# Expert-FFN piece loop: weight preparation redistributed across ScalarE, VectorE and TensorE, with new semaphores and wait order

A Trainium2 kernel in raw Bass, reviewed for correctness before it was run.

## The reference

~~~python
import numpy as np
import jax
import jax.numpy as jnp
def _softmax(x, axis=-1):
    return jax.nn.softmax(x, axis=axis)
def _gelu(x):
    return jax.nn.gelu(x, approximate=True)
def _silu(x):
    return jax.nn.silu(x)
def _sigmoid(x):
    return jax.nn.sigmoid(x)
def _layernorm(x, axis=-1, eps=1e-05):
    m = jnp.mean(x, axis=axis, keepdims=True)
    v = jnp.var(x, axis=axis, keepdims=True)
    return (x - m) / jnp.sqrt(v + eps)
def _scatter_add(tgt, idx, src, axis=0):
    return tgt.at[idx].add(src)
def _segment_sum(src, seg, n):
    return jax.ops.segment_sum(src, seg, n)
kernel_name = 'mk_metaformer_d1_conv_nhwc512_r4_04e763'
def setup_inputs(seed: int=0):
    np.random.seed(seed)
    _w = jnp.asarray
    def _rec_inputs():
        import jax
        import jax.numpy as jnp
        _gk = jax.random.key(seed)
        x = -0.0003957 + 1 * jax.random.normal(jax.random.fold_in(_gk, 1), (4, 32, 49, 128), jnp.float32)
        return x
    x = _rec_inputs()
    def _L0_conv_setup():
        import jax, jax.numpy as jnp
        import numpy as np
        ALPHA = 2.0
        V_TH = 1.0
        H = 8
        @jax.custom_vjp
        def atan_spike(x):
            return (x >= 0.0).astype(x.dtype)
        def _spike_fwd(x):
            return (atan_spike(x), x)
        def _spike_bwd(x, g):
            pi_half = jnp.asarray(np.pi / 2, x.dtype)
            grad = ALPHA / 2.0 / (1.0 + (pi_half * ALPHA * x) ** 2)
            return (g * grad,)
        atan_spike.defvjp(_spike_fwd, _spike_bwd)
        def lif(x_seq, w):
            sg = jax.nn.sigmoid(w)
            def step(v, x):
                h = v + (x - v) * sg
                s = atan_spike(h - V_TH)
                v_new = h * (1.0 - jax.lax.stop_gradient(s))
                return (v_new, s)
            v0 = jnp.zeros_like(x_seq[0])
            _, spikes = jax.lax.scan(step, v0, x_seq)
            return spikes
        key = jax.random.key(seed)
        ks = jax.random.split(key, 6)
        T, B, N, C = (4, 32, 49, 128)
        s = 0.02
        return {'x': jax.random.normal(ks[0], (T, B, N, C), dtype=jnp.float32), 'Wq': jax.random.normal(ks[1], (C, C), dtype=jnp.float32) * s, 'Wk': jax.random.normal(ks[2], (C, C), dtype=jnp.float32) * s, 'Wv': jax.random.normal(ks[3], (C, C), dtype=jnp.float32) * s, 'Wp': jax.random.normal(ks[4], (C, C), dtype=jnp.float32) * s, 'bp': jax.random.normal(ks[5], (C,), dtype=jnp.float32) * s, 'wq': jnp.zeros((), jnp.float32), 'wk': jnp.zeros((), jnp.float32), 'wv': jnp.zeros((), jnp.float32), 'wa': jnp.zeros((), jnp.float32), 'wp': jnp.zeros((), jnp.float32)}
    _L0_conv_all = _L0_conv_setup()
    _L0_conv_in = {k: v for k, v in _L0_conv_all.items() if k in ('Wq', 'Wk', 'Wv', 'Wp', 'bp', 'wq', 'wk', 'wv', 'wa', 'wp')}
    del _L0_conv_all
    def _L0_ffn_setup():
        import jax, jax.numpy as jnp
        import numpy as np
        B, L, D, H, E, K = (8, 2048, 128, 512, 8, 2)
        SCALE = 0.02
        key = jax.random.key(seed)
        ks = jax.random.split(key, 6)
        return {'x': jax.random.normal(ks[0], (B, L, D), dtype=jnp.float32), 'Wg': jax.random.normal(ks[1], (D, E), dtype=jnp.float32) * SCALE, 'W1': jax.random.normal(ks[2], (E, D, H), dtype=jnp.float32) * SCALE, 'b1': jax.random.normal(ks[3], (E, H), dtype=jnp.float32) * SCALE, 'W2': jax.random.normal(ks[4], (E, H, D), dtype=jnp.float32) * SCALE, 'b2': jax.random.normal(ks[5], (E, D), dtype=jnp.float32) * SCALE}
    _L0_ffn_all = _L0_ffn_setup()
    _L0_ffn_in = {k: v for k, v in _L0_ffn_all.items() if k in ('Wg', 'W1', 'b1', 'W2', 'b2')}
    del _L0_ffn_all
    return {'x': x, 'L0_conv_Wq': _L0_conv_in['Wq'], 'L0_conv_Wk': _L0_conv_in['Wk'], 'L0_conv_Wv': _L0_conv_in['Wv'], 'L0_conv_Wp': _L0_conv_in['Wp'], 'L0_conv_bp': _L0_conv_in['bp'], 'L0_conv_wq': _L0_conv_in['wq'], 'L0_conv_wk': _L0_conv_in['wk'], 'L0_conv_wv': _L0_conv_in['wv'], 'L0_conv_wa': _L0_conv_in['wa'], 'L0_conv_wp': _L0_conv_in['wp'], 'L0_ffn_Wg': _L0_ffn_in['Wg'], 'L0_ffn_W1': _L0_ffn_in['W1'], 'L0_ffn_b1': _L0_ffn_in['b1'], 'L0_ffn_W2': _L0_ffn_in['W2'], 'L0_ffn_b2': _L0_ffn_in['b2']}
def reference(x, L0_conv_Wq, L0_conv_Wk, L0_conv_Wv, L0_conv_Wp, L0_conv_bp, L0_conv_wq, L0_conv_wk, L0_conv_wv, L0_conv_wa, L0_conv_wp, L0_ffn_Wg, L0_ffn_W1, L0_ffn_b1, L0_ffn_W2, L0_ffn_b2):
    import jax
    import jax.numpy as jnp
    def _L0_conv_ref(x, Wq, Wk, Wv, Wp, bp, wq, wk, wv, wa, wp):
        import jax, jax.numpy as jnp
        import numpy as np
        ALPHA = 2.0
        V_TH = 1.0
        H = 8
        @jax.custom_vjp
        def atan_spike(x):
            return (x >= 0.0).astype(x.dtype)
        def _spike_fwd(x):
            return (atan_spike(x), x)
        def _spike_bwd(x, g):
            pi_half = jnp.asarray(np.pi / 2, x.dtype)
            grad = ALPHA / 2.0 / (1.0 + (pi_half * ALPHA * x) ** 2)
            return (g * grad,)
        atan_spike.defvjp(_spike_fwd, _spike_bwd)
        def lif(x_seq, w):
            sg = jax.nn.sigmoid(w)
            def step(v, x):
                h = v + (x - v) * sg
                s = atan_spike(h - V_TH)
                v_new = h * (1.0 - jax.lax.stop_gradient(s))
                return (v_new, s)
            v0 = jnp.zeros_like(x_seq[0])
            _, spikes = jax.lax.scan(step, v0, x_seq)
            return spikes
        T, B, N, C = x.shape
        d = C // H
        scale = d ** (-0.5)
        xf = x.reshape(T * B, N, C)
        def qkv(W, w_lif):
            y = lif(xf @ W.T, w_lif)
            return y.reshape(T, B, N, H, d).transpose(0, 1, 3, 2, 4)
        q = qkv(Wq, wq)
        k = qkv(Wk, wk)
        v = qkv(Wv, wv)
        attn = jnp.einsum('tbhnd,tbhmd->tbhnm', q, k) * scale
        y = jnp.einsum('tbhnm,tbhmd->tbhnd', attn, v)
        y = y.swapaxes(3, 4).reshape(T, B, N, C)
        y = lif(y, wa)
        out = lif(y.reshape(T * B, N, C) @ Wp.T + bp, wp)
        return out.reshape(T, B, N, C)
    def _L0_ffn_ref(x, Wg, W1, b1, W2, b2):
        import jax, jax.numpy as jnp
        import numpy as np
        B, L, D, H, E, K = (8, 2048, 128, 512, 8, 2)
        SCALE = 0.02
        b, l, d = x.shape
        xt = x.reshape(-1, d)
        T = xt.shape[0]
        gate = jax.nn.softmax(xt @ Wg, axis=-1)
        topv, topi = jax.lax.top_k(gate, K)
        topv = topv / (jnp.sum(topv, axis=-1, keepdims=True) + 1e-06)
        scores = jnp.zeros((T, E), dtype=xt.dtype).at[jnp.arange(T)[:, None], topi].set(topv)
        out = jnp.zeros_like(xt)
        for e in range(E):
            h = jax.nn.gelu(xt @ W1[e] + b1[e], approximate=False)
            ye = h @ W2[e] + b2[e]
            out = out + ye * scores[:, e:e + 1]
        return out.reshape(b, l, d)
    def _gn(v, G=32, eps=1e-05):
        B_, H_, W_, C_ = v.shape
        g = v.reshape(B_, H_, W_, G, C_ // G)
        m = jnp.mean(g, axis=(1, 2, 4), keepdims=True)
        s = jnp.var(g, axis=(1, 2, 4), keepdims=True)
        return ((g - m) / jnp.sqrt(s + eps)).reshape(v.shape)
    def _ln_c(v, eps=1e-06):
        m = jnp.mean(v, axis=-1, keepdims=True)
        s = jnp.var(v, axis=-1, keepdims=True)
        return (v - m) / jnp.sqrt(s + eps)
    def _ln_t(v, eps=1e-05):
        m = jnp.mean(v, axis=-1, keepdims=True)
        s = jnp.var(v, axis=-1, keepdims=True)
        return (v - m) / jnp.sqrt(s + eps)
    def _to_tokens(v):
        B_, H_, W_, C_ = v.shape
        return v.reshape(B_, H_ * W_, C_)
    def _from_tokens(t, like):
        return t.reshape(like.shape)
    x = x + _L0_conv_ref(_ln_c(x), L0_conv_Wq, L0_conv_Wk, L0_conv_Wv, L0_conv_Wp, L0_conv_bp, L0_conv_wq, L0_conv_wk, L0_conv_wv, L0_conv_wa, L0_conv_wp)
    t = _to_tokens(x)
    t = t + _L0_ffn_ref(_ln_t(t), L0_ffn_Wg, L0_ffn_W1, L0_ffn_b1, L0_ffn_W2, L0_ffn_b2)
    x = _from_tokens(t, x)
    return x
_drawn_inputs = setup_inputs
def setup_inputs(seed=0):
    import zlib
    import numpy as np
    out = dict(_drawn_inputs(seed))
    spreads = {}
    factors = {'L0_ffn_b1': 8.0, 'L0_ffn_b2': 3.868}
    for name, (base, spread) in spreads.items():
        noise = np.random.default_rng([zlib.crc32(name.encode()), seed]).standard_normal(out[name].shape)
        drawn = base * np.exp(spread * noise) if base else spread * noise
        out[name] = jnp.asarray(drawn.astype(out[name].dtype))
    for name, factor in factors.items():
        out[name] = (out[name] * factor).astype(out[name].dtype)
    return out
~~~

## The kernel before

This version passed the check below.

Parts that the change does not touch are left out, as marked.

~~~python
from contextlib import ExitStack
import concourse.bass as bass
from concourse import mybir
ALU = mybir.AluOpType
ACT = mybir.ActivationFunctionType
AX = mybir.AxisListType
F32 = mybir.dt.float32
BF16 = mybir.dt.bfloat16
F32R = mybir.dt.float32r
I32 = mybir.dt.int32
F16 = mybir.dt.float16
class Steps:
    def __init__(self, engine, semaphore):
        self.engine, self.semaphore, self.base, self.count = engine, semaphore, 0, 0
    def mark(self, instruction):
        instruction.then_inc(self.semaphore, 1)
        self.count += 1
        return self.count
    def wait(self, mark):
        self.engine.wait_ge(self.semaphore, self.base + mark)
def metaformer_block(nc, x, Wq, Wk, Wv, Wp, bp, lif_w, Wg, W1, b1, W2, b2, out):
    T, B, N, C = x.shape
    TB = T * B
    E, _, HID = W1.shape
    HB = HID // 128
    HEADS = 8
    D = C // HEADS
    NPAD = 64
    PAIRS = TB // 2
    LN1_EPS, LN2_EPS, GATE_EPS = 1e-6, 1e-5, 1e-6
    TOK = TB * N
    TILES = TOK // 128
    R = 7
    G = TILES // R
    SB = 8
    BLOCKS = TB // SB
    BC = SB * N
    LAG = 3
    Y_BEHIND = 2
    SLOTS = BLOCKS + LAG
    assert C == 128 and TB == 128 and HID % 128 == 0 and TOK % (128 * R) == 0 and N <= NPAD and BC <= 512
    W = R * 128
    GATE_CUTS = [0, 7, 15, 23, 30, 36, 39, 42, 45, TILES]
    GR = max(b - a for a, b in zip(GATE_CUTS, GATE_CUTS[1:]))
    BT = BLOCKS // T
    CHOOSE_FROM = 11
    YROWS = BC + -BC % 16
    MASK_AT, Y_AT = 3, 4
    RESIDUAL_AT, STATS_AT, NORM_AT, SPREAD_AT = 1, 2, 6, 13
    ROWS = 256
    SENDING = 3
    HALVES = ROWS // 128
    CAP = TOK + ROWS
    PIECES = 2 * TOK // ROWS + E - 1
    PIECES += -PIECES % 4
    PAYLOAD = C + 2
    SKIPPED = 2.0 ** 20
    COUNTS = -(-TOK // ROWS)
    assert 2 * TOK % ROWS == 0
    AHEAD = 2
    DEEP = 4
    assert PIECES % DEEP == 0
    x_v = x.rearrange("t b n c -> (t b n) c").rearrange("(k p) c -> p k c", p=128)
    out_v = out.rearrange("t b n c -> (t b n) c").rearrange("(k p) c -> p k c", p=128)
    GATED = list(zip(GATE_CUTS[:-1], GATE_CUTS[1:]))
    GATES = len(GATED)
# ... lines 67 to 79 left out
    END = max(norm2_slot.values()) + 3
# ... lines 81 to 99 left out
    ON_VECTOR = [(0, 0)]
    norm_order = [x for s in range(-1, END) for x in norms(s)]
    ON_SCALAR = [x for x in norm_order if x not in ON_VECTOR]
# ... lines 103 to 109 left out
    with ctx:
        def sb(name, shape, dt=F32):
            return ctx.enter_context(nc.sbuf_tensor(name, shape, dt))
        def sem(name):
            return ctx.enter_context(nc.semaphore(name))
        PS = ctx.enter_context(nc.psum_tensor("PS", [128, 8, 512], F32))
        RING, KVT_BANK, KV_BANK, Y_BANK, GATE_BANK, OUT_BANK = 0, 2, 3, 5, 6, 7
        X = sb("X", [128, TILES, C])
        XN = sb("XN", [128, R, C])
# ... lines 119 to 121 left out
        H = [H_all[:, i] for i in range(3)]
        U = sb("U", [128, 4, N])
        VV = sb("VV", [128, 4, N])
        OM = sb("OM", [128, 4, N])
        KVT = [sb(f"KVT{i}", [128, 2, 4, 128], BF16) for i in range(2)]
        KV = [sb(f"KV{i}", [128, 4, 2, 128], BF16) for i in range(2)]
        y_cols = [sb(f"y_cols{i}", [128, SB, N], F16) for i in range(2)]
        y_turned = [sb(f"y_turned{i}", [128, 1, YROWS], F16) for i in range(2)]
        HY = [sb(f"HY{i}", [128, BC]) for i in range(2)]
        VY = sb("VY", [128, BT, BC])
# ... lines 132 to 149 left out
        Wg_s = sb("Wg_s", [128, E])
        W2_s = sb("W2_s", [128, E, HB, C])
        b1r = sb("b1r", [E * HB, 128])
        b1c = sb("b1c", [128, E * HB])
        b2b = sb("b2b", [128, E, C])
        rank = sb("rank", [128, E])
        score = sb("score", [128, TILES, 2])
        XG = [sb(f"XG{i}", [128, GR, PAYLOAD]) for i in range(SENDING)]
        w1_high = [sb(f"w1_high{i}", [128, HID], F32R) for i in range(2)]
        w1_low = [sb(f"w1_low{i}", [128, HID], F32R) for i in range(2)]
        rows_high = [sb(f"rows_high{i}", [128, ROWS], F32R) for i in range(2)]
        rows_low = [sb(f"rows_low{i}", [128, ROWS], F32R) for i in range(2)]
        pad_rows = sb("pad_rows", [128, HALVES, PAYLOAD])
        twice_token = sb("twice_token", [128, TILES])
        gate = sb("gate", [128, 7, GR, E])
        gate1 = sb("gate1", [128, 6, GR])
        chosen = sb("chosen", [128, GR + 1, E], BF16)
        before = sb("before", [128, 128], BF16)
        all_ones = sb("all_ones", [128, 128], BF16)
        filled = sb("filled", [128, E])
        place = [sb(f"place{i}", [128, 2, GR], I32) for i in range(SENDING)]
        upto = sb("upto", [128, E, E])
        region = sb("region", [128, E])
        counts_at = sb("counts_at", [128, COUNTS])
        piece_no = sb("piece_no", [128, PIECES])
        count1 = sb("count1", [128, 5, E])
        piece_rank = sb("piece_rank", [128, PIECES])
        piece_f = sb("piece_f", [128, 2, PIECES])
        piece_expert = sb("piece_expert", [128, PIECES], I32)
        piece_start = sb("piece_start", [128, PIECES], I32)
        region_end = sb("region_end", [128, E], I32)
        rows_in = [sb(f"rows_in{i}", [128, HALVES, PAYLOAD]) for i in range(DEEP)]
        target = [sb(f"target{i}", [128, HALVES], I32) for i in range(DEEP)]
        lneps1 = sb("lneps1", [128, 1])
        lneps2 = sb("lneps2", [128, 1])
        hid = [sb(f"hid{i}", [128, HB, ROWS]) for i in range(2)]
        w2_now = [sb(f"w2_now{i}", [128, HB * C])[:] for i in range(2)]
        rows_out = [osp[:].bitcast(F32)[:, i * ROWS:(i + 1) * ROWS].rearrange("p (a c) -> p a c", a=HALVES)
                    for i in range(DEEP)]
        spare = VY[:].rearrange("p n b -> p (n b)")
        passed = spare[:, 0:2 * PIECES * E].rearrange("p (k j e) -> p k j e", k=2, e=E)
        tally = spare[:, 2 * PIECES * E:2 * PIECES * E + E * COUNTS].rearrange("p (e m) -> p e m", e=E)
        W1_s = H_all[:].rearrange("p i w s n -> p (i w s n)")[:, 0:E * HID].rearrange("p (e h) -> p e h", e=E)
        y_rows = nc.dram_tensor("y_rows", (BLOCKS * YROWS, C), F16, kind="Internal").ap()
        shares = ([xT[:, i * 2 * W:(i + 1) * 2 * W] for i in range(3)]
                  + [W1_s.rearrange("p e h -> p (e h)")[:, i * 2 * W:(i + 1) * 2 * W] for i in range(2)]
                  + [W2_s[:].rearrange("p e b c -> p (e b c)")[:, i * 2 * W:(i + 1) * 2 * W] for i in range(2)])
        shares = [a.rearrange("p (n k c) -> p n k c", k=2, c=C) for a in shares]
        by_expert = nc.dram_tensor("by_expert", (E * CAP + ROWS, PAYLOAD), F32, kind="Internal").ap()
        by_token = nc.dram_tensor("by_token", (2 * TOK, C), F32, kind="Internal").ap()
        by_token_v = by_token.rearrange("(n p k) c -> p n k c", p=128, k=2)
        x_in = [sem(f"x_in{g}") for g in range(G)]
        w_in = sem("w_in")
        ffn_in = sem("ffn_in")
        w1_in = sem("w1_in")
        consts = sem("consts")
        dve = sem("dve_step")
        actst = sem("act_step")
        pools = sem("pool_step")
        lw_exp = sem("lw_exp")
        sg_ready = sem("sg_ready")
        w_turned = sem("w_turned")
        w_ready = sem("w_ready")
        wp_split = sem("wp_split")
        var_ready = sem("var_ready")
        std_ready = sem("std_ready")
        rstd_ready = sem("rstd_ready")
        shift_ready = sem("shift_ready")
        token_ready = sem("token_ready")
        xn_ready = sem("xn_ready")
        xt_turned = sem("xt_turned")
        ring_done = sem("ring_done")
        ring_copied = sem("ring_copied")
        block_done = sem("block_done")
        kvt_turned = sem("kvt_turned")
        kvt_copied = sem("kvt_copied")
        kv_done = sem("kv_done")
        kv_masked = sem("kv_masked")
        y_done = sem("y_done")
        y_copied = sem("y_copied")
        no_rows_set = sem("no_rows_set")
        rows_padded = sem("rows_padded")
        y_out = [sem(f"y_out{i}") for i in range(2)]
        y_back = [sem(f"y_back{i}") for i in range(2)]
        y_scaled = sem("y_scaled")
        hy_used = sem("hy_used")
        ysp_ready = sem("ysp_ready")
        osp_ready = sem("osp_ready")
        osp_turned = sem("osp_turned")
        res_added = sem("res_added")
        logits_done = sem("logits_done")
        gate_in = sem("gate_in")
        gate_exp = sem("gate_exp")
        logits_used = sem("logits_used")
        chosen_ready = sem("chosen_ready")
        first_ready = sem("first_ready")
        filled_ready = sem("filled_ready")
        ranked = sem("ranked")
        place_ready = sem("place_ready")
        scattered = [sem(f"scattered{i}") for i in range(SENDING)]
        region_ready = sem("region_ready")
        pieces_ready = sem("pieces_ready")
        padded = sem("padded")
        piece_in = [sem(f"piece_in{i}") for i in range(DEEP)]
        piece_read = sem("piece_read")
        piece_turned = sem("piece_turned")
        piece_copied = sem("piece_copied")
        w1_set = sem("w1_set")
        w2_set = sem("w2_set")
        up_done = sem("up_done")
        gelu_done = sem("gelu_done")
        down_done = sem("down_done")
        rows_ready = sem("rows_ready")
        rows_taken = sem("rows_taken")
        rows_sent = [sem(f"rows_sent{i}") for i in range(DEEP)]
        shares_in = [sem(f"shares_in{g}") for g in range(G)]
        second_weighed = sem("second_weighed")
        out_ready = sem("out_ready")
        stored = sem("stored")
        block = ctx.enter_context(nc.Block())
        @block.sync
        def _(sp):
            load_x = lambda g: sp.dma_start(X[:, R * g:R * g + R, :], x_v[:, R * g:R * g + R, :])
            load_x(0).then_inc(x_in[0], 16)
            sp.wait_ge(w_in, 16 * 7)
            for g in range(1, G):
                load_x(g).then_inc(x_in[g], 16)
            sp.dma_start(W2_s[:], W2.rearrange("e (b h) c -> h e b c", h=128)).then_inc(ffn_in, 16)
            sp.dma_start(b1r[:], b1.rearrange("e (b h) -> (e b) h", h=128)).then_inc(ffn_in, 16)
            sp.dma_start(b2b[:], b2.rearrange("e c -> (e c)").partition_broadcast(128)
                         .rearrange("p (e c) -> p e c", c=C)).then_inc(ffn_in, 16)
            sp.wait_ge(no_rows_set, 1)
            with nc.allow_non_contiguous_dma(reason="the rows between two blocks"):
                sp.dma_start(y_rows.rearrange("(i r) c -> i (r c)", r=YROWS)[:, BC * C:YROWS * C],
                             no_rows[:]).then_inc(rows_padded, 16)
            sp.wait_ge(rows_padded, 16)
            def reshape_y(i):
                block = y_rows[i * YROWS:i * YROWS + YROWS, :]
                sp.wait_ge(y_copied, i + 1)
                with nc.allow_non_contiguous_dma(reason="a channel's tokens of one image"):
                    sp.dma_start(block[0:BC, :].rearrange("r c -> (r c)").rearrange("(b c n) -> c b n", b=SB, n=N),
                                 y_cols[i % 2][:]).then_inc(y_out[i % 2], 16)
                sp.wait_ge(y_out[i % 2], 16 * (i // 2 + 1))
                if i >= 2:
                    sp.wait_ge(y_scaled, i - 1)
# ... lines 295 to 297 left out
            sp.wait_ge(osp_ready, BLOCKS)
            sp.dma_start(W1_s, W1.rearrange("e c h -> c e h")).then_inc(w1_in, 16)
            sp.wait_ge(region_ready, 1)
            pad_src = pad_rows[:]
            for e in range(E // 2):
                end = sp.value_load(region_end[0:1, e:e + 1], min_val=e * CAP, max_val=e * CAP + TOK)
                sp.dma_start(by_expert[bass.ds(end, ROWS), :].rearrange("(p a) c -> p a c", a=HALVES),
                             pad_src).then_inc(padded, 16)
            sp.wait_ge(pieces_ready, 1)
            sp.wait_ge(padded, 16 * (E + 1))
            for i in range(SENDING):
                last = max(g for g in range(GATES) if g % SENDING == i)
                sp.wait_ge(scattered[i], sent_until(last + SENDING))
            with sp.Fori(0, PIECES // DEEP) as i:
                for b in range(DEEP):
                    start = sp.value_load(piece_start[0:1, bass.ds(DEEP * i + b, 1)], min_val=0, max_val=E * CAP)
                    sp.wait_ge(piece_read, DEEP * i + b + 1)
                    sp.dma_start(rows_in[b][:], by_expert[bass.ds(start, ROWS), :]
                                 .rearrange("(p a) c -> p a c", a=HALVES)).then_inc(piece_in[b], 16)
            for b in range(DEEP):
                sp.wait_ge(rows_sent[b], 16 * HALVES * (PIECES // DEEP))
            sp.wait_ge(down_done, PIECES + AHEAD)
            for g in range(G):
                sp.dma_start(shares[g], by_token_v[:, R * g:R * g + R]).then_inc(shares_in[g], 16)
# ... lines 322 to 326 left out
        def _(pool):
# ... lines 328 to 353 left out
            for table, pattern, channel in ((twice_token, [[256, TILES]], 2), (region, [[CAP, E]], 0),
                                            (counts_at, [[ROWS, COUNTS]], 0), (piece_no, [[1, PIECES]], 0)):
                pool.iota(table[:], pattern=pattern, base=0, channel_multiplier=channel,
                          allow_small_or_imprecise_dtypes=True).then_inc(consts, 1)
# ... lines 358 to 361 left out
            def scatter(g):
# ... lines 363 to 366 left out
                for r in range(GATED[g][1] - GATED[g][0]):
                    for k in range(2):
                        pool.indirect_dma_start(by_expert, bass.IndirectOffsetOnAxis(
                            ap=place[g % SENDING][:, k, r:r + 1], axis=0), XG[g % SENDING][:, r, :], None).then_inc(scattered[g % SENDING], 16)
            for slot in range(-1, END):
# ... lines 372 to 374 left out
            pool.reg_mov(last_row, 2 * TOK - 1)
            with pool.Fori(0, PIECES // DEEP) as i:
                for b in range(DEEP):
                    pool.wait_ge(piece_read, DEEP * (i + 1) + b + 1)
                    pool.wait_ge(rows_ready, AHEAD + DEEP * i + b + 1)
                    pool.sem_inc(rows_taken, 1)
                    for a in range(HALVES):
                        pool.indirect_dma_start(by_token, bass.IndirectOffsetOnAxis(
                            ap=target[b][:, a:a + 1], axis=0), rows_out[b][:, a, :], None,
                            bounds_check=last_row, oob_is_err=False).then_inc(rows_sent[b], 16)
        NCONST = 13
        @block.scalar
        def _(act):
# ... lines 388 to 413 left out
            def copy_item(item):
# ... lines 415 to 418 left out
                if kind == "turn":
                    k0, k1 = turn_cuts(w, b)[c]
                    nc.scalar.activation(xT[:, 128 * k0:128 * k1], bank[:, 0:128 * (k1 - k0)],
                                         ACT.Copy).then_inc(ring_copied, 1)
                    return
                slot = b + (LAG if w == 3 else 0)
# ... lines 425 to 431 left out
                else:
                    nc.scalar.activation(dst, src, ACT.Copy, scale=sg[:, w:w + 1]).then_inc(ring_copied, 1)
            def copy_kvt(i):
                act.wait_ge(kvt_turned, i + 1)
                if i >= 2:
                    act.wait_ge(kv_done, i - 1)
                nc.scalar.activation(KVT[i % 2][:].rearrange("p w a c -> p (w a c)"), PS[:, KVT_BANK, :].bitcast(BF16),
                                     ACT.Copy).then_inc(kvt_copied, 1)
            def copy_y(i):
                act.wait_ge(y_done, i + 1)
                if i >= 2:
                    act.wait_ge(y_out[i % 2], 16 * (i // 2))
                nc.scalar.activation(y_cols[i % 2][:].rearrange("p b n -> p (b n)"), PS[:, Y_BANK, 0:BC],
                                     ACT.Copy, scale=D ** -0.5).then_inc(y_copied, 1)
            def scale_y(i):
                act.wait_ge(y_back[i % 2], 16 * (i // 2 + 1))
                if i >= 2:
                    act.wait_ge(hy_used, i - 1)
                nc.scalar.activation(HY[i % 2][:], y_turned[i % 2][:, 0, 0:BC], ACT.Copy,
                                     scale=sg[:, 3:4]).then_inc(y_scaled, 1)
            def gate_exponents(g):
# ... lines 453 to 456 left out
            for slot in range(-1, END):
                if slot < 0:
                    spread(0, 0)
                    act.wait_ge(w_turned, 1)
                    nc.scalar.activation(wT[:].rearrange("p a c -> p (a c)"), PS[:, 0, :],
                                         ACT.Copy).then_inc(w_ready, 1)
                    act.wait_ge(sg_ready, 1)
                if 1 <= slot <= BLOCKS:
                    copy_kvt(slot - 1)
                for it in ring[slot][0]:
                    copy_item(it)
                if slot >= 0:
                    for x_ in norms(slot):
                        spread(*x_)
                if 0 <= slot - Y_BEHIND < BLOCKS:
                    scale_y(slot - Y_BEHIND)
                if 1 <= slot <= BLOCKS:
                    copy_y(slot - 1)
                if slot >= 0:
                    for x_ in norms(slot):
                        normalise(*x_)
                for it in ring[slot][1]:
                    copy_item(it)
                for g in gate_group(slot, 1):
                    gate_exponents(g)
            act.wait_ge(region_ready, 1)
            for e in range(E // 2, E):
                end = act.value_load(region_end[0:1, e:e + 1], min_val=e * CAP, max_val=e * CAP + TOK)
                act.dma_start(by_expert[bass.ds(end, ROWS), :].rearrange("(p a) c -> p a c", a=HALVES),
                              pad_rows[:]).then_inc(padded, 16)
            act.dma_start(by_expert[E * CAP:E * CAP + ROWS, :].rearrange("(p a) c -> p a c", a=HALVES),
                          pad_rows[:]).then_inc(padded, 16)
            def expert_on_act(j):
                return act.value_load(piece_expert[0:1, bass.ds(j, 1)], min_val=0, max_val=E - 1)
            def gelu(j, b):
                e = expert_on_act(j)
                act.wait_ge(down_done, j + 1)
                for hb in range(HB):
                    act.wait_ge(up_done, HB * (j + AHEAD) + hb + 1)
                    nc.scalar.activation(hid[b][:, hb, :], PS[:, hb, 0:ROWS], ACT.Gelu,
                                         bias=b1c[:, bass.ds(e * HB + hb, 1)]).then_inc(gelu_done, 1)
            def set_w2(j, b):
                e = expert_on_act(j)
                act.wait_ge(down_done, j + 1)
                nc.scalar.activation(w2_now[b],
                                     W2_s[:].rearrange("p e b c -> p (e b c)")[:, bass.ds(e * HB * C, HB * C)],
                                     ACT.Copy).then_inc(w2_set, 1)
            act.wait_ge(pieces_ready, 1)
            set_w2(0, 0)
            with act.Fori(0, PIECES // DEEP - 1) as i:
                for b in range(DEEP):
                    gelu(DEEP * i + b, b % 2)
                    set_w2(DEEP * i + b + 1, (b + 1) % 2)
            for j in range(PIECES - DEEP, PIECES):
                gelu(j, j % 2)
                if j < PIECES - 1:
                    set_w2(j + 1, (j + 1) % 2)
            for g in range(G):
                act.wait_ge(shares_in[g], 16)
                for r in range(R):
                    n = R * g + r
                    m = nc.scalar.activation(shares[g][:, r, 1, :], shares[g][:, r, 1, :], ACT.Copy,
                                             scale=score[:, n, 1:2])
                m.then_inc(second_weighed, 1)
        @block.vector
        def _(v):
            steps = Steps(v, dve)
            do = steps.mark
            do(v.memset(lneps1[:], LN1_EPS))
            do(v.memset(lneps2[:], LN2_EPS))
            def chain(ins):
                steps.wait(do(ins))
            norm_mark = {}
            def norm_stats(phase, g, stage):
                k0, k1 = tiles(phase, g)
                s = stats[:, k0:k1, :].rearrange("p n s -> p s n")
                l = ln[:, phase, :, k0:k1]
                if stage == 0:
                    steps.wait(row_stats_step[0])
                    norm_mark["gap"] = do(v.tensor_tensor(l[:, 1, :], s[:, 1, :], s[:, 4, :], ALU.subtract))
                elif stage == 1:
                    norm_mark["sum"] = do(v.tensor_tensor(l[:, 0, :], s[:, 1, :], s[:, 4, :], ALU.add))
                elif stage == 2:
                    norm_mark["squares"] = do(v.tensor_tensor(l[:, 2, :], s[:, 2, :], s[:, 5, :], ALU.add))
                elif stage == 3:
                    steps.wait(norm_mark["gap"])
                    norm_mark["gap"] = do(v.tensor_tensor(l[:, 1, :], l[:, 1, :], l[:, 1, :], ALU.mult))
                elif stage == 4:
                    steps.wait(norm_mark["sum"])
                    norm_mark["mean"] = do(v.tensor_scalar(l[:, 0, :], l[:, 0, :], 0.5, None, ALU.mult))
                elif stage == 5:
                    steps.wait(max(norm_mark["gap"], norm_mark["squares"]))
                    v.scalar_tensor_tensor(l[:, 3, :], l[:, 1, :], C / 4.0, l[:, 2, :], ALU.mult,
# ... lines 550 to 757 left out
            v.sem_inc(piece_read, DEEP)
            v.sem_inc(rows_ready, AHEAD)
            first_norm()
            prepare_states()
# ... lines 762 to 812 left out
                            v.sem_inc(block_done, 1)
                else:
                    for point in range(3 * SB):
                        norm_stage(slot, point)
                        gate_stage(slot, point)
                if slot == 0:
                    split_wp()
            chain(v.tensor_copy(region_end[:], filled[:]))
            v.sem_inc(region_ready, 1)
            spread_to = lambda a, n: a.unsqueeze(1).to_broadcast([128, n, E])
            chain(v.tensor_tensor(count1[:, 0], filled[:], region[:], ALU.subtract))
            chain(v.tensor_tensor(tally, counts_at[:].unsqueeze(1).to_broadcast([128, E, COUNTS]),
                                  count1[:, 0].unsqueeze(2).to_broadcast([128, E, COUNTS]), ALU.is_lt))
            chain(v.tensor_reduce(count1[:, 1], tally, AX.X, ALU.add))
            chain(v.tensor_tensor(tally[:, :, 0:E], upto[:], spread_to(count1[:, 1], E), ALU.mult))
            chain(v.tensor_reduce(count1[:, 2], tally[:, :, 0:E], AX.X, ALU.add))
            chain(v.tensor_scalar(count1[:, 3], count1[:, 1], -float(ROWS), float(CAP), ALU.mult, ALU.add))
            chain(v.tensor_tensor(passed[:, 0], piece_no[:].unsqueeze(2).to_broadcast([128, PIECES, E]),
                                  spread_to(count1[:, 2], PIECES), ALU.is_ge))
            chain(v.tensor_reduce(piece_f[:, 0], passed[:, 0], AX.X, ALU.add))
            chain(v.tensor_scalar(piece_f[:, 0], piece_f[:, 0], E - 1.0, None, ALU.min))
            chain(v.tensor_scalar(piece_rank[:], piece_f[:, 0], -1.0, float(E), ALU.mult, ALU.add))
            chain(v.tensor_copy(piece_expert[:], piece_f[:, 0]))
            chain(v.tensor_tensor(passed[:, 1], passed[:, 0], spread_to(count1[:, 3], PIECES), ALU.mult))
            chain(v.tensor_reduce(piece_f[:, 1], passed[:, 1], AX.X, ALU.add))
            chain(v.scalar_tensor_tensor(piece_f[:, 1], piece_no[:], float(ROWS), piece_f[:, 1], ALU.mult, ALU.add))
            chain(v.tensor_scalar(piece_start[:], piece_f[:, 1], float(E * CAP), None, ALU.min))
            v.wait_ge(ffn_in, 16 * 3)
            v.wait_ge(w_turned, 2)
            v.wait_ge(w1_in, 16)
            v.tensor_copy(b1c[:], PS[:, 1, 0:E * HB]).then_inc(pieces_ready, 1)
            v.wait_ge(pieces_ready, 1)
            def set_up(j, b):
                e = v.value_load(piece_expert[0:1, bass.ds(j, 1)], min_val=0, max_val=E - 1)
                w1 = W1_s.rearrange("p e h -> p (e h)")[:, bass.ds(e * HID, HID)]
                rows = PS[:, 6 + b % 2, 0:ROWS]
                v.wait_ge(up_done, HB * (j + 1))
                v.tensor_copy(w1_high[b % 2][:], w1).then_inc(w1_set, 1)
                v.wait_ge(piece_turned, j + 1)
                v.tensor_copy(rows_high[b % 2][:], rows).then_inc(piece_copied, 1)
                v.wait_ge(w1_set, 2 * j + 1)
                v.tensor_tensor(w1_low[b % 2][:], w1, w1_high[b % 2][:].bitcast(F32), ALU.subtract).then_inc(w1_set, 1)
                v.wait_ge(piece_copied, 2 * j + 1)
                v.tensor_tensor(rows_low[b % 2][:], rows, rows_high[b % 2][:].bitcast(F32),
                                ALU.subtract).then_inc(piece_copied, 1)
            def set_target(j, b, n):
                v.wait_ge(piece_turned, j + 1)
                if not (isinstance(n, int) and n == 0):
                    v.wait_ge(rows_sent[b], 16 * HALVES * n)
                v.scalar_tensor_tensor(target[b][:], rows_in[b][:, :, C + 1], piece_rank[:, bass.ds(j, 1)],
                                       rows_in[b][:, :, C], ALU.not_equal, ALU.add).then_inc(piece_read, 1)
            def add_b2(j, b):
                e = v.value_load(piece_expert[0:1, bass.ds(j, 1)], min_val=0, max_val=E - 1)
                v.wait_ge(down_done, AHEAD + j + 1)
                b2_e = b2b[:].rearrange("p e c -> p (e c)")[:, bass.ds(e * C, C)]
                v.tensor_tensor(rows_out[b], PS[:, 4 + b % 2, 0:ROWS].rearrange("p (a c) -> p a c", a=HALVES),
                                b2_e.unsqueeze(1).to_broadcast([128, HALVES, C]), ALU.add).then_inc(rows_ready, 1)
            def next_piece(j, b, n):
                b2, n2 = (b + AHEAD) % DEEP, n + (b + AHEAD) // DEEP
                set_up(j + AHEAD, b2)
                add_b2(j, b)
                set_target(j + AHEAD, b2, n2)
            for j in range(AHEAD):
                set_up(j, j)
                set_target(j, j, 0)
            for b in range(DEEP):
                next_piece(b, b, 0)
            with v.Fori(1, PIECES // DEEP - 1) as i:
                for b in range(DEEP):
                    next_piece(DEEP * i + b, b, i)
            for b in range(DEEP - AHEAD):
                next_piece(PIECES - DEEP + b, b, PIECES // DEEP - 1)
            for b in range(DEEP - AHEAD, DEEP):
                add_b2(PIECES - DEEP + b, b)
            for g in range(G):
                v.wait_ge(shares_in[g], 16)
                rows = X[:, R * g:R * g + R, :]
# ... lines 890 to 897 left out
        def _(pe):
# ... lines 899 to 981 left out
            def count_before(g):
# ... lines 983 to 985 left out
                for r in range(n):
                    m = pe.matmul(small[:, r + 1:n + 1, :], all_ones[:],
                                  chosen[:, r:r + 1, :].to_broadcast([128, n - r, E]), start=False, stop=(r == n - 1))
                m.then_inc(ranked, 1)
            pe.sem_inc(up_done, AHEAD * HB)
            pe.sem_inc(down_done, AHEAD)
            for slot in range(-1, END):
                for phase, g in norms(slot):
                    if phase:
                        turn_out(g)
                if 1 <= slot <= BLOCKS:
                    turn_kv(slot - 1)
                first = 1 if slot >= 0 else len(ring[slot][0])
                for it in ring[slot][0][:first]:
                    ring_item(it)
                if 1 <= slot <= BLOCKS:
                    key_value(slot - 1)
                for g in gate_group(slot, 1):
                    logits(g)
                for it in ring[slot][0][first:]:
                    ring_item(it)
                if 1 <= slot <= BLOCKS:
                    query(slot - 1)
                for it in ring[slot][1]:
                    ring_item(it)
                for g in gate_group(slot, 1):
                    count_before(g)
            pe.wait_ge(ffn_in, 16 * 3)
            pe.wait_ge(ring_copied, len(item_rank))
            pe.transpose(PS[:, 1, 0:E * HB], b1r[:], identf[0:E * HB, 0:E * HB]).then_inc(w_turned, 1)
            def turn_piece(j, b, n):
                pe.wait_ge(piece_in[b], 16 * (n + 1))
                for a in range(HALVES):
                    m = pe.transpose(PS[:, 6 + b % 2, a * 128:a * 128 + 128], rows_in[b][:, a, 0:C], identf[:])
                m.then_inc(piece_turned, 1)
            def up(j, b, after_first=True):
                pe.wait_ge(w1_set, 2 * j + 2)
                pe.wait_ge(piece_copied, 2 * j + 2)
                for hb in range(HB):
                    if after_first:
                        pe.wait_ge(gelu_done, HB * (j - 1) + hb + 1)
                    cols = slice(hb * 128, hb * 128 + 128)
                    high, low = w1_high[b % 2][:, cols], w1_low[b % 2][:, cols]
                    rows, rows_l = rows_high[b % 2][:], rows_low[b % 2][:]
                    pe.matmul(PS[:, hb, 0:ROWS], high, rows, start=True, stop=False)
                    pe.matmul(PS[:, hb, 0:ROWS], high, rows_l, start=False, stop=False)
                    pe.matmul(PS[:, hb, 0:ROWS], low, rows, start=False, stop=True).then_inc(up_done, 1)
            def down(j, b):
                pe.wait_ge(w2_set, j + 1)
                pe.wait_ge(rows_ready, j + 1)
                pe.wait_ge(gelu_done, HB * (j + 1))
                for a in range(HALVES):
                    for hb in range(HB):
                        m = pe.matmul(PS[:, 4 + b % 2, a * 128:a * 128 + 128], hid[b % 2][:, hb, a * 128:a * 128 + 128],
                                      w2_now[b % 2][:, hb * C:hb * C + C], start=(hb == 0), stop=(hb == HB - 1))
                m.then_inc(down_done, 1)
            turn_piece(0, 0, 0)
            turn_piece(1, 1, 0)
            up(0, 0, after_first=False)
            def next_products(j, b, n):
                turn_piece(j + AHEAD, (b + AHEAD) % DEEP, n + (b + AHEAD) // DEEP)
                up(j + 1, (b + 1) % DEEP)
                down(j, b)
            with pe.Fori(0, PIECES // DEEP - 1) as i:
                for b in range(DEEP):
                    next_products(DEEP * i + b, b, i)
            for b in range(DEEP - AHEAD):
                next_products(PIECES - DEEP + b, b, PIECES // DEEP - 1)
            up(PIECES - 1, DEEP - 1)
            down(PIECES - 2, DEEP - 2)
            down(PIECES - 1, DEEP - 1)
_INS = ["x", "L0_conv_Wq", "L0_conv_Wk", "L0_conv_Wv", "L0_conv_Wp", "L0_conv_bp", "lif_w", "L0_ffn_Wg",
        "L0_ffn_W1", "L0_ffn_b1", "L0_ffn_W2", "L0_ffn_b2"]
def kernel(**inputs):
    import numpy as np
    import concourse.bacc as bacc
    from concourse import mybir as mb
    from concourse.bass_utils import run_bass_kernel_spmd
    lifs = [np.reshape(inputs[f"L0_conv_{n}"], (1,)) for n in ("wq", "wk", "wv", "wa", "wp")]
    inputs = {**inputs, "lif_w": np.concatenate(lifs)}
    nc = bacc.Bacc("TRN2", target_bir_lowering=False, num_devices=1)
    arrays, args = {}, []
    for name in _INS:
        a = np.ascontiguousarray(inputs[name])
        arrays[f"in_{name}"] = a
        args.append(nc.dram_tensor(f"in_{name}", a.shape, mb.dt.from_np(a.dtype), kind="ExternalInput").ap())
    out = nc.dram_tensor("out", inputs["x"].shape, mb.dt.float32, kind="ExternalOutput").ap()
    metaformer_block(nc, *args, out)
    r = run_bass_kernel_spmd(nc, [arrays], core_ids=[0])
    return r.results[0]["out"]
~~~

## The change

The change takes work off VectorE in the loop over routed pieces. ScalarE now rounds the chosen expert's W1 into `w1_high`, two pieces ahead. To free ScalarE for that, the per-piece copy of W2 into `w2_now` is dropped: TensorE loads the expert number itself and reads the W2 slice straight from `W2_s` at a register offset. VectorE keeps the row split and the low part of W1, and copies the turned rows before it waits for the weight buffers.

~~~diff
--- before.py
+++ after.py
@@ -182,9 +182,8 @@
         target = [sb(f"target{i}", [128, HALVES], I32) for i in range(DEEP)]
         lneps1 = sb("lneps1", [128, 1])
         lneps2 = sb("lneps2", [128, 1])
         hid = [sb(f"hid{i}", [128, HB, ROWS]) for i in range(2)]
-        w2_now = [sb(f"w2_now{i}", [128, HB * C])[:] for i in range(2)]
         rows_out = [osp[:].bitcast(F32)[:, i * ROWS:(i + 1) * ROWS].rearrange("p (a c) -> p a c", a=HALVES)
                     for i in range(DEEP)]
         spare = VY[:].rearrange("p n b -> p (n b)")
         passed = spare[:, 0:2 * PIECES * E].rearrange("p (k j e) -> p k j e", k=2, e=E)
@@ -254,9 +253,9 @@
         piece_read = sem("piece_read")
         piece_turned = sem("piece_turned")
         piece_copied = sem("piece_copied")
         w1_set = sem("w1_set")
-        w2_set = sem("w2_set")
+        w1_rounded = sem("w1_rounded")
         up_done = sem("up_done")
         gelu_done = sem("gelu_done")
         down_done = sem("down_done")
         rows_ready = sem("rows_ready")
@@ -494,24 +493,25 @@
                 for hb in range(HB):
                     act.wait_ge(up_done, HB * (j + AHEAD) + hb + 1)
                     nc.scalar.activation(hid[b][:, hb, :], PS[:, hb, 0:ROWS], ACT.Gelu,
                                          bias=b1c[:, bass.ds(e * HB + hb, 1)]).then_inc(gelu_done, 1)
-            def set_w2(j, b):
+            def round_w1(j, b):
                 e = expert_on_act(j)
-                act.wait_ge(down_done, j + 1)
-                nc.scalar.activation(w2_now[b],
-                                     W2_s[:].rearrange("p e b c -> p (e b c)")[:, bass.ds(e * HB * C, HB * C)],
-                                     ACT.Copy).then_inc(w2_set, 1)
+                act.wait_ge(up_done, HB * (j + 1))
+                nc.scalar.activation(w1_high[b][:], W1_s.rearrange("p e h -> p (e h)")[:, bass.ds(e * HID, HID)],
+                                     ACT.Copy).then_inc(w1_rounded, 1)
             act.wait_ge(pieces_ready, 1)
-            set_w2(0, 0)
+            act.wait_ge(w1_in, 16)
+            for j in range(AHEAD):
+                round_w1(j, j % 2)
             with act.Fori(0, PIECES // DEEP - 1) as i:
                 for b in range(DEEP):
                     gelu(DEEP * i + b, b % 2)
-                    set_w2(DEEP * i + b + 1, (b + 1) % 2)
+                    round_w1(DEEP * i + b + AHEAD, b % 2)
             for j in range(PIECES - DEEP, PIECES):
                 gelu(j, j % 2)
-                if j < PIECES - 1:
-                    set_w2(j + 1, (j + 1) % 2)
+                if j < PIECES - AHEAD:
+                    round_w1(j + AHEAD, j % 2)
             for g in range(G):
                 act.wait_ge(shares_in[g], 16)
                 for r in range(R):
                     n = R * g + r
@@ -845,13 +845,12 @@
             def set_up(j, b):
                 e = v.value_load(piece_expert[0:1, bass.ds(j, 1)], min_val=0, max_val=E - 1)
                 w1 = W1_s.rearrange("p e h -> p (e h)")[:, bass.ds(e * HID, HID)]
                 rows = PS[:, 6 + b % 2, 0:ROWS]
-                v.wait_ge(up_done, HB * (j + 1))
-                v.tensor_copy(w1_high[b % 2][:], w1).then_inc(w1_set, 1)
                 v.wait_ge(piece_turned, j + 1)
                 v.tensor_copy(rows_high[b % 2][:], rows).then_inc(piece_copied, 1)
-                v.wait_ge(w1_set, 2 * j + 1)
+                v.wait_ge(up_done, HB * (j + 1))
+                v.wait_ge(w1_rounded, j + 1)
                 v.tensor_tensor(w1_low[b % 2][:], w1, w1_high[b % 2][:].bitcast(F32), ALU.subtract).then_inc(w1_set, 1)
                 v.wait_ge(piece_copied, 2 * j + 1)
                 v.tensor_tensor(rows_low[b % 2][:], rows, rows_high[b % 2][:].bitcast(F32),
                                 ALU.subtract).then_inc(piece_copied, 1)
@@ -1018,9 +1017,9 @@
                 for a in range(HALVES):
                     m = pe.transpose(PS[:, 6 + b % 2, a * 128:a * 128 + 128], rows_in[b][:, a, 0:C], identf[:])
                 m.then_inc(piece_turned, 1)
             def up(j, b, after_first=True):
-                pe.wait_ge(w1_set, 2 * j + 2)
+                pe.wait_ge(w1_set, j + 1)
                 pe.wait_ge(piece_copied, 2 * j + 2)
                 for hb in range(HB):
                     if after_first:
                         pe.wait_ge(gelu_done, HB * (j - 1) + hb + 1)
@@ -1030,16 +1029,18 @@
                     pe.matmul(PS[:, hb, 0:ROWS], high, rows, start=True, stop=False)
                     pe.matmul(PS[:, hb, 0:ROWS], high, rows_l, start=False, stop=False)
                     pe.matmul(PS[:, hb, 0:ROWS], low, rows, start=False, stop=True).then_inc(up_done, 1)
             def down(j, b):
-                pe.wait_ge(w2_set, j + 1)
+                e = pe.value_load(piece_expert[0:1, bass.ds(j, 1)], min_val=0, max_val=E - 1)
+                w2 = W2_s[:].rearrange("p e b c -> p (e b c)")
                 pe.wait_ge(rows_ready, j + 1)
                 pe.wait_ge(gelu_done, HB * (j + 1))
                 for a in range(HALVES):
                     for hb in range(HB):
                         m = pe.matmul(PS[:, 4 + b % 2, a * 128:a * 128 + 128], hid[b % 2][:, hb, a * 128:a * 128 + 128],
-                                      w2_now[b % 2][:, hb * C:hb * C + C], start=(hb == 0), stop=(hb == HB - 1))
+                                      w2[:, bass.ds(e * (HB * C) + hb * C, C)], start=(hb == 0), stop=(hb == HB - 1))
                 m.then_inc(down_done, 1)
+            pe.wait_ge(pieces_ready, 1)
             turn_piece(0, 0, 0)
             turn_piece(1, 1, 0)
             up(0, 0, after_first=False)
             def next_products(j, b, n):
~~~

## The check

The check is the build for the chip, then a run in the instruction-level simulator with its race detector on. The run must end, and the outputs must be finite and agree with the reference within bounds. The ways it can end:

A. it passes
B. a data race: two accesses to the same memory (SBUF, PSUM or DRAM) that nothing orders, a PSUM bank conflict among them
C. a semaphore race: a wait that different increments can meet, or an increment or clear that is not ordered with a wait and can change what the wait sees
D. deadlock or hang: instructions wait on each other for ever, whether the build finds the cycle, the simulator stops, or the run times out
E. NaN or inf turns up in an output or on the way
F. wrong values: finite, but they differ from the reference by more than the check allows
G. a read of memory that was never written or still holds another tile's data, or an access out of bounds
H. the build refuses the kernel: no space, an operand or instruction that the hardware rules do not allow, or a check of the builder such as low-precision accumulation
I. the chip stops the program with an error

## The review, before the run

Constants: HB=4, AHEAD=2, DEEP=4, TOK=6272, PIECES=49+7=56. `up_done` starts at 8 and `down_done` at 2, so after `up(j)` the former is 4(j+3).

**`w1_high[j%2]`, writer now ScalarE.**
- The earlier readers are `up(j-2)` on TensorE and the `w1_low` subtraction of piece j-2 on VectorE.
- `act.wait_ge(up_done, HB * (j + 1))` is exactly the end of `up(j-2)`. That product itself waited for `w1_set >= j-1`, so the VectorE read is covered too.
- Forward, VectorE waits `v.wait_ge(w1_rounded, j + 1)`, then increments `w1_set`. TensorE waits `pe.wait_ge(w1_set, j + 1)`. The chain from ScalarE to TensorE is transitive and complete.
- `w1_set` now has one increment per piece, and the new threshold matches.

**Trip counts of `round_w1`.** Two run before the loop. The loop covers j=0..51 and rounds 2..53. The tail rounds 54 and 55 under `if j < PIECES - AHEAD`. That makes 56, one per `set_up`. Parity agrees because AHEAD is 2.

**`rows_high[j%2]`, the place that deserves the least trust.** VectorE now writes it before its `up_done` wait, while `up(j-2)` reads it.
- The remaining guard is `v.wait_ge(piece_turned, j + 1)`.
- TensorE order is turn 0, turn 1, up 0, then (turn j+2, up j+1, down j). So turn(j) follows up(j-2) for every j≥2: turn 2 after up 0, turn 3 after up 1.
- The Trainium skill's TensorE page says matmuls start and complete in program order, so the transpose's increment implies those reads are over.
- The existing code already relies on this: `m.then_inc(down_done, 1)` on the last of eight matmuls protects `hid`.
- `w1_low` and `rows_low` are still written after the `up_done` wait.

**`W2_s`.**
- TensorE waited `ffn_in, 16 * 3` before the loop.
- The output shares later overwrite `W2_s`, but sync waits `down_done, PIECES + AHEAD` first, and `down` is now the reader. That closes it directly.
- The offset `e * (HB * C) + hb * C` peaks at 3584+384, plus 128 = 4096, the end of the row. The layout is that of the old copy.

**`piece_expert` on TensorE.** VectorE finishes it before `pieces_ready`, and the new `pe.wait_ge(pieces_ready, 1)` precedes the first `down`. The b1 transpose that VectorE needs for `pieces_ready` (`w_turned` 2) is issued before that wait, so there is no cycle.

**`W1_s`.** ScalarE now waits `w1_in, 16`. Its last read precedes the last `up`, hence the last `down`, hence the overwriting shares.

**Deadlock.**
- `set_up(j+2)` needs `round_w1(j+2)`, which follows `gelu(j)`.
- `gelu(j)` needs `up(j)` and `down(j-2)`. These lie in `next_products(j-1)` and `next_products(j-2)`.
- `up(j+1)` needs `set_up(j+1)`, whose rounding follows `gelu(j-1)`.
- `down(j)` needs `add_b2(j-2)`.
- Every dependency points to an earlier stage, and the first two pieces are seeded by the initial increments.

**PSUM.**
- `up(0)` writes bank 1 only after VectorE's `b1c` copy, now by `pieces_ready` as well as by `w1_set`.
- Removing the `w2_set` wait drops one ordering from ScalarE to `down`. `gelu_done >= HB * (j + 1)` still orders it after ScalarE's earlier reads of bank 5.
- Banks 6 and 7 are unchanged: turn(j) follows `up(j-2)`, which waited for both row copies.

**Numerics.** `w1_high` is still a float32r destination, now written by a ScalarE Copy. The low part is W1 minus the value actually stored, so high plus low stays consistent. The down product stays fp32 with the same operands.

**Build.** Semaphore count is unchanged and 4 KiB per partition is freed. The new forms are `value_load` on TensorE, a register offset on the matmul's moving operand, and float32r out of ScalarE. Nothing on the pages forbids them, and dynamic free-dimension offsets are already used on other engines. This is the main residual risk.

Chances: A 0.87, B 0.03, C 0.01, D 0.02, E 0.005, F 0.02, G 0.005, H 0.035, I 0.005.

Forecast: A

## The result

The version passed the check. It also gave the right result on a Trainium2 chip.

## Which parts matter

Each of these was run through the same check:

- the change without its part at lines 849 to 853 (from `v.wait_ge(up_done, HB * (j + 1))`) of the kernel before: failed with a data race ("RaceCondition: Single-core race (core 0) / WRITE(w1_high0) without proper synchronization with prior op WRITE(w1_high0) which is Activation instruction #280, but this WRITE is only synchronized with Activation instructions through #274. / Prior Instruction I-1382 : ACT Activation out=[dt.float32r@w1_high0_set:[[512, 128], [1, 512]]] in=[dt.float32@H_all_set:R[Activation_tmp_1380][[4704, 128], [1, 512]], 0, 1, 0] func=ActivationFunctionType.Copy  update:S[w1_rounded]++1")

## Why

PIECES is 56, HB is 4 and AHEAD is 2. `up_done` starts at 8, so it reads 4(j+3) when `up(j)` ends.

**`w1_high`.** ScalarE is now its only writer.
- Against older readers, `act.wait_ge(up_done, HB * (j + 1))` means `up(j-2)` has ended. Pieces 0 and 1 pass on the seed of 8, and piece 2 needs 12, the end of `up(0)`.
- VectorE's read for piece j-2 is covered through TensorE, because `up(j-2)` waited for `pe.wait_ge(w1_set, j + 1)` at its own j, which is j-1 here.
- Forward, `v.wait_ge(w1_rounded, j + 1)` stands before the subtraction, the subtraction increments `w1_set`, and TensorE waits on that.
- Taken alone, a threshold of `HB * j` would be one product short. From piece 2 on, though, ScalarE runs `round_w1(j)` after `gelu(j-2)`, whose last wait on `up_done` already asks for HB·(j+1), so the wait in `round_w1` looks implied (not run).

**The run with a part left out.** That run kept the old hunk of `set_up` beside the new `round_w1`.
- `w1_high` then had two writers. VectorE waited for `up_done`, and nothing made it wait for `w1_rounded`.
- The tool names that pair: `WRITE(w1_high0) without proper synchronization with prior op WRITE(w1_high0)`, the earlier one being an Activation with `update:S[w1_rounded]++1`.
- So waiting for `up_done` alone does not order VectorE after ScalarE's rounding for the coming piece.
- The run reverts the hunk as a whole. It does not separate deleting VectorE's copy from adding the `w1_rounded` wait, and it does not test the moved `up_done` wait alone.

**`w1_set` counts.** One increment per piece replaces two, and the wait went from `2 * j + 2` to `j + 1`. With the old threshold, `up(0)` would ask for 2 before piece 0 had given more than 1. VectorE's priming of piece 1 could still supply the second, but `up(1)` would ask for 4, and the fourth increment comes from `set_up(3)`, which itself waits for the end of `up(1)`, so both would wait for ever (not run).

**`rows_high`.** VectorE writes it before the `up_done` wait, so within `set_up` it is `v.wait_ge(piece_turned, j + 1)` that protects the reads of `up(j-2)`. From piece 3 on, `add_b2(j-3)`, which VectorE runs before `set_up(j)`, also waits for `down(j-3)`, and that follows `up(j-2)` on TensorE; piece 2 has the `piece_turned` wait alone. In TensorE's program `turn_piece` 2 follows `up(0)` and `turn_piece` 3 follows `up(1)`. The Trainium skill's page "TensorE: Matmul & The Clock Gate" states that matmuls start and complete in program order, so the transpose's increment comes after those reads. The race detector accepted this order in the passing run. Had `turn_piece(2, ...)` been moved ahead of `up(0, 0, after_first=False)`, this guard would be gone (not run). `w1_low` and `rows_low` stay behind `v.wait_ge(up_done, HB * (j + 1))`.

**`W2_s`.** TensorE reads it directly, after its own `pe.wait_ge(ffn_in, 16 * 3)`. Later loads reuse the memory as `shares`, but sync first waits `sp.wait_ge(down_done, PIECES + AHEAD)`, which is 58: the seed of 2 and all 56 `down` calls. The largest slice is 7·512 + 3·128 = 3968 to 4096, the end of the row. The operands are the same fp32 values that the dropped copy carried.

**Expert number and `W1_s`.** `pe.wait_ge(pieces_ready, 1)` orders TensorE's `value_load` after `piece_expert`. That order also follows from `w1_set` in `up(0)`, so the line may be redundant (not run). ScalarE's `act.wait_ge(w1_in, 16)` is likewise implied by `pieces_ready`, since VectorE waits for `w1_in` before that increment (not run without it).

**Progress.** The rounding for piece j+2 follows `gelu(j)`, which needs `up(j)` and `down(j-2)`. Both stand earlier in TensorE's program than `up(j+2)`, which consumes the rounding. Two primed pieces, 52 in the loop and 2 in the tail give 56 roundings for 56 `set_up` calls.

**Not settled.** No run isolates the `rows_high` reordering, the `w1_rounded` wait or the two start-up waits. No timing is shown.

## On a chip

The right result on the Trainium2 chip is shown, so correctness there is settled for that run. A simulator pass alone would leave open whether matmuls finish in issue order on silicon, on which the `rows_high` guard leans; the skill page "TensorE: Matmul & The Clock Gate" supports that they do. Whether the change makes the kernel faster is not shown.

## The review in hindsight

The forecast of A was right. The deciding step was the one on `w1_high`: it translated `act.wait_ge(up_done, HB * (j + 1))` into "exactly the end of `up(j-2)`" and then noticed that this product had itself waited for VectorE's subtraction. That closed both readers with one wait. The run with the old hunk restored shows that this buffer races when VectorE's old copy stays beside ScalarE's rounding; it does not test the wait against the readers.

The review also found a guard that changed silently. VectorE's write of `rows_high` lost its `up_done` wait, and the review replaced it by counting `turn_piece` against `up` in TensorE's program order. The pass agrees with that argument, though no run isolates it.

The build risk was given 0.035 for `value_load` on TensorE, a register offset on the moving operand and a float32r output from ScalarE. The build accepted all three. The review did not say that the new `w1_in` wait on ScalarE and the `pieces_ready` wait on TensorE look implied by other waits; that has no effect on the forecast.

## What to carry to other kernels

When the writing of a buffer moves to another engine, check that the old writer is gone and that every later user on the old engine waits for the new writer's semaphore. A wait that only shows the previous readers are done does not order two writers for the coming piece, as the run with the old hunk restored shows. When a write is hoisted above a wait, find which remaining wait implies the dropped one, and count it out in the reader's program order. When increments per trip change, recompute every threshold on that semaphore.
